# Synchronisation of the VectorE state-recurrence chain: one semaphore per chain link and batch half instead of the shared step counter, with the decay product moved earlier

A Trainium2 kernel in raw Bass, reviewed for correctness before it was run.

## The reference

~~~python
import numpy as np
import jax
import jax.numpy as jnp
def _softmax(x, axis=-1):
    return jax.nn.softmax(x, axis=axis)
def _gelu(x):
    return jax.nn.gelu(x, approximate=True)
def _silu(x):
    return jax.nn.silu(x)
def _sigmoid(x):
    return jax.nn.sigmoid(x)
def _layernorm(x, axis=-1, eps=1e-05):
    m = jnp.mean(x, axis=axis, keepdims=True)
    v = jnp.var(x, axis=axis, keepdims=True)
    return (x - m) / jnp.sqrt(v + eps)
def _scatter_add(tgt, idx, src, axis=0):
    return tgt.at[idx].add(src)
def _segment_sum(src, seg, n):
    return jax.ops.segment_sum(src, seg, n)
kernel_name = 'mk_seq_postln_d1_jaxref_r8_bbe017'
def setup_inputs(seed: int=0):
    np.random.seed(seed)
    _w = jnp.asarray
    def _L0_attn_setup():
        import jax, jax.numpy as jnp
        import numpy as np
        B, L, D_IN, D_OUT, H = (4, 256, 128, 128, 16)
        DH = D_OUT // H
        EPS = 1e-06
        def _rmsnorm(x, w):
            var = jnp.mean(jnp.square(x), axis=-1, keepdims=True)
            return x * jax.lax.rsqrt(var + EPS) * w
        key = jax.random.key(seed)
        ks = jax.random.split(key, 12)
        s_in = 1.0 / np.sqrt(D_IN)
        s_out = 1.0 / np.sqrt(D_OUT)
        return {'x': jax.random.normal(ks[0], (B, L, D_IN), jnp.float32), 'Wq': jax.random.normal(ks[1], (D_OUT, D_IN), jnp.float32) * s_in, 'Wk': jax.random.normal(ks[2], (D_OUT, D_IN), jnp.float32) * s_in, 'Wv': jax.random.normal(ks[3], (D_OUT, D_IN), jnp.float32) * s_in, 'Wg': jax.random.normal(ks[4], (D_OUT, D_IN), jnp.float32) * s_in, 'Wb': jax.random.normal(ks[5], (D_OUT, D_IN), jnp.float32) * s_in, 'Wa': jax.random.normal(ks[6], (H, D_IN), jnp.float32) * s_in, 'dt_bias': jnp.ones((H,), jnp.float32), 'A_log': jnp.log(jax.random.uniform(ks[7], (H,), jnp.float32, 0.001, 16.0)), 'norm_w': jnp.ones((DH,), jnp.float32), 'Wo': jax.random.normal(ks[8], (D_OUT, D_OUT), jnp.float32) * s_out, 'bo': jnp.zeros((D_OUT,), jnp.float32)}
    _L0_attn_in = _L0_attn_setup()
    def _L0_ffn_setup():
        import jax, jax.numpy as jnp
        import numpy as np
        S, B, H, I, E = (64, 2, 128, 352, 8)
        key = jax.random.key(seed)
        ks = jax.random.split(key, 5)
        return {'hidden_states': jax.random.normal(ks[0], (S, B, H), dtype=jnp.float32), 'router_w': jax.random.normal(ks[1], (E, H), dtype=jnp.float32) * 0.02, 'gate_w': jax.random.normal(ks[2], (E, I, H), dtype=jnp.float32) * 0.02, 'up_w': jax.random.normal(ks[3], (E, I, H), dtype=jnp.float32) * 0.02, 'down_w': jax.random.normal(ks[4], (E, H, I), dtype=jnp.float32) * 0.02}
    _L0_ffn_in = _L0_ffn_setup()
    _d = {'L0_attn_x': _L0_attn_in['x'], 'L0_attn_Wq': _L0_attn_in['Wq'], 'L0_attn_Wk': _L0_attn_in['Wk'], 'L0_attn_Wv': _L0_attn_in['Wv'], 'L0_attn_Wg': _L0_attn_in['Wg'], 'L0_attn_Wb': _L0_attn_in['Wb'], 'L0_attn_Wa': _L0_attn_in['Wa'], 'L0_attn_dt_bias': _L0_attn_in['dt_bias'], 'L0_attn_A_log': _L0_attn_in['A_log'], 'L0_attn_norm_w': _L0_attn_in['norm_w'], 'L0_attn_Wo': _L0_attn_in['Wo'], 'L0_attn_bo': _L0_attn_in['bo'], 'L0_ffn_router_w': _L0_ffn_in['router_w'], 'L0_ffn_gate_w': _L0_ffn_in['gate_w'], 'L0_ffn_up_w': _L0_ffn_in['up_w'], 'L0_ffn_down_w': _L0_ffn_in['down_w']}
    _x0 = _d['L0_attn_x']
    _d['L0_attn_x'] = jax.random.normal(jax.random.fold_in(jax.random.key(seed), 1), (16, 512, 128), dtype=_x0.dtype)
    del _x0
    return _d
def reference(L0_attn_x, L0_attn_Wq, L0_attn_Wk, L0_attn_Wv, L0_attn_Wg, L0_attn_Wb, L0_attn_Wa, L0_attn_dt_bias, L0_attn_A_log, L0_attn_norm_w, L0_attn_Wo, L0_attn_bo, L0_ffn_router_w, L0_ffn_gate_w, L0_ffn_up_w, L0_ffn_down_w):
    def _L0_attn_ref(x, Wq, Wk, Wv, Wg, Wb, Wa, dt_bias, A_log, norm_w, Wo, bo):
        import jax, jax.numpy as jnp
        import numpy as np
        B, L, D_IN, D_OUT, H = (4, 256, 128, 128, 16)
        DH = D_OUT // H
        EPS = 1e-06
        def _rmsnorm(x, w):
            var = jnp.mean(jnp.square(x), axis=-1, keepdims=True)
            return x * jax.lax.rsqrt(var + EPS) * w
        b, l, _ = x.shape
        q = (x @ Wq.T).reshape(b, l, H, DH)
        k = (x @ Wk.T).reshape(b, l, H, DH)
        v = (x @ Wv.T).reshape(b, l, H, DH)
        gate = (x @ Wg.T).reshape(b, l, H, DH)
        beta = jax.nn.sigmoid(x @ Wb.T).reshape(b, l, H, DH)
        alpha = jnp.exp(-jnp.exp(A_log)[None, None, :] * jax.nn.softplus(x @ Wa.T + dt_bias))
        q = q / jnp.linalg.norm(q, axis=-1, keepdims=True) / np.sqrt(DH)
        k = k / jnp.linalg.norm(k, axis=-1, keepdims=True)
        def step(S, inp):
            k_t, q_t, v_t, beta_t, a_t = inp
            S = S * a_t[..., None, None]
            kv_mem = jnp.einsum('bhd,bhde->bhe', k_t, S)
            delta = (v_t - kv_mem) * beta_t
            S = S + k_t[..., :, None] * delta[..., None, :]
            y_t = jnp.einsum('bhd,bhde->bhe', q_t, S)
            return (S, y_t)
        tfirst = lambda a: jnp.moveaxis(a, 1, 0)
        S0 = jnp.zeros((b, H, DH, DH), x.dtype)
        _, ys = jax.lax.scan(step, S0, (tfirst(k), tfirst(q), tfirst(v), tfirst(beta), tfirst(alpha)))
        ys = jnp.moveaxis(ys, 0, 1)
        ctx = _rmsnorm(ys, norm_w) * jax.nn.silu(gate)
        ctx = ctx.reshape(b, l, D_OUT)
        return ctx @ Wo.T + bo
    def _L0_ffn_ref(hidden_states, router_w, gate_w, up_w, down_w):
        import jax, jax.numpy as jnp
        import numpy as np
        S, B, H, I, E = (64, 2, 128, 352, 8)
        router_logits = jnp.einsum('sbh,eh->sbe', hidden_states, router_w)
        routing_indices = jnp.argmax(router_logits, axis=-1)
        out = jnp.zeros_like(hidden_states)
        for e in range(E):
            mask = (routing_indices == e)[..., None]
            xe = jnp.where(mask, hidden_states, 0.0)
            g = jnp.einsum('sbh,ih->sbi', xe, gate_w[e])
            u = jnp.einsum('sbh,ih->sbi', xe, up_w[e])
            ye = jnp.einsum('sbi,hi->sbh', jax.nn.silu(g) * u, down_w[e])
            out = out + jnp.where(mask, ye, 0.0)
        return out
    x = L0_attn_x
    x = _layernorm(x + _L0_attn_ref(x, L0_attn_Wq, L0_attn_Wk, L0_attn_Wv, L0_attn_Wg, L0_attn_Wb, L0_attn_Wa, L0_attn_dt_bias, L0_attn_A_log, L0_attn_norm_w, L0_attn_Wo, L0_attn_bo), axis=-1)
    x = _layernorm(x + _L0_ffn_ref(x, L0_ffn_router_w, L0_ffn_gate_w, L0_ffn_up_w, L0_ffn_down_w), axis=-1)
    return x
_drawn_inputs = setup_inputs
def setup_inputs(seed=0):
    import zlib
    import numpy as np
    out = dict(_drawn_inputs(seed))
    spreads = {'L0_attn_dt_bias': (1.0, 0.6), 'L0_attn_norm_w': (1.0, 0.2), 'L0_attn_bo': (0.0, 0.1)}
    factors = {'L0_ffn_router_w': 6.232,
     'L0_ffn_gate_w': 5.903,
     'L0_ffn_up_w': 5.862,
     'L0_ffn_down_w': 5.863}
    for name, (base, spread) in spreads.items():
        noise = np.random.default_rng([zlib.crc32(name.encode()), seed]).standard_normal(out[name].shape)
        drawn = base * np.exp(spread * noise) if base else spread * noise
        out[name] = jnp.asarray(drawn.astype(out[name].dtype))
    for name, factor in factors.items():
        out[name] = (out[name] * factor).astype(out[name].dtype)
    return out
~~~

## The kernel before

This version passed the check below.

Parts that the change does not touch are left out, as marked.

~~~python
from contextlib import ExitStack
import concourse.bass as bass
from concourse import mybir
F32 = mybir.dt.float32
I32 = mybir.dt.int32
ALU = mybir.AluOpType
ACT = mybir.ActivationFunctionType
AX = mybir.AxisListType.X
P = 128
NB, L, D = 16, 512, 128
H, DH = 16, 8
T, C = 32, 4
NW, NCH = L // T, T // C
WN = NB * T
NN = NB * NCH
TW = WN // P
NT = NW * TW
E, I = 8, 352
IC = (I + P - 1) // P
MT = NT + E
LN_EPS, RMS_EPS = 1e-5, 1e-6
PRE_ONLY, FIRST, FULL, LAST, POST_ONLY = range(5)
HAS_PRE = (True, True, True, False, False)
HAS_CHAIN = (False, True, True, True, False)
HAS_POST = (False, False, True, True, True)
# ... lines 26 to 33 left out
class Steps:
    def __init__(self, sem):
        self.sem, self.order, self.kind = sem, {}, None
    def count(self, kind):
        return len(self.order[kind])
    def value(self, label, kind, body):
        at = self.order[kind].index(label) + 1
        if kind == PRE_ONLY:
# ... lines 42 to 48 left out
        return (body - 1) * self.count(FULL) + at
def kind_of(win, first, last):
    return FIRST if first else LAST if last else FULL
def block_kernel(nc, t):
    ctx = ExitStack()
    with ctx:
        def sb(name, shape, dt=F32):
            return ctx.enter_context(nc.sbuf_tensor(name, shape, dt))
        def sem(name):
            return ctx.enter_context(nc.semaphore(name))
# ... lines 59 to 90 left out
        def sa(name, shape):
            return att.enter_context(nc.sbuf_tensor(name, shape, F32))
# ... lines 93 to 116 left out
        S = two_a("S", [P, NB, DH])
# ... lines 118 to 128 left out
        psum = ctx.enter_context(nc.psum_tensor("banks", [P, 8, WN], F32))
# ... lines 130 to 141 left out
        U = 4
# ... lines 143 to 180 left out
        def attention_done(eng):
            for st, last in ((pe, "router"), (act, "logits"), (pool, "ln_shift"), (dve, f"mv{TW - 1}")):
                eng.wait_ge(st.sem, st.value(last, POST_ONLY, NW))
        def route(eng):
            v, n = nc.vector, 0
            def link(ins):
                nonlocal n
                n += 1
                ins.then_inc(s_route, 1)
                eng.wait_ge(s_route, n)
            def over_t(x):
# ... lines 192 to 240 left out
        def finish_sync(eng):
# ... lines 242 to 250 left out
            def stage(i, u, more):
                tile = i * U + u
                eng.wait_ge(s_y, tile + 1)
                eng.dma_start(t["y_sorted"][bass.ds(tile * P, P), :], ys[u][:, :]).then_inc(s_ys[u], 16)
                if not isinstance(i, int) or i == 0:
                    eng.wait_ge(s_xturn, tile + 1)
                    load(tile + U, u)
            sorted_tiles(eng, stage)
            def out(i, par):
                eng.wait_ge(s_norm, 4 * (i * 2 + par) + 4)
                eng.dma_start(t["out"][bass.ds(i * 2 + par, 1), :, :].rearrange("o p n -> (o p) n"),
                              out_y[par][:, :, :].rearrange("p i d -> p (i d)")).then_inc(s_out[par], 16)
            token_windows(eng, out)
            for par in range(2):
                eng.wait_ge(s_out[par], 16 * (NW // 2))
        def finish_pe(eng):
            attention_done(eng)
# ... lines 268 to 287 left out
            def h_turn(i, u):
# ... lines 289 to 291 left out
                for c in range(IC):
                    last = tr(hturn_ps[:, c * P:(c + 1) * P], hid[par][:, c * P:(c + 1) * P], ident[:, :])
                last.then_inc(s_hturn, 1)
            def down(i, u):
                tile, par = i * U + u, u % 2
# ... lines 297 to 299 left out
                for c in range(IC):
                    last = mm(down_ps[:, 0:D], hid_t[par][:, c, :],
                              down_we[:, c, :, :].rearrange("p e d -> p (e d)")[:, bass.ds(at, D)],
                              start=(c == 0), stop=(c == IC - 1))
                last.then_inc(s_down, 1)
            def stage(i, u, more):
                j, w = (i, u + 1) if u < U - 1 else (i + 1, 0)
                if more:
                    x_turn(j, w)
# ... lines 309 to 315 left out
        def finish_act(eng):
            attention_done(eng)
            A = nc.scalar.activation
# ... lines 319 to 333 left out
            def stage(i, u, more):
                j, w = (i, u + 1) if u < U - 1 else (i + 1, 0)
                if more:
                    x_copy(j, w)
# ... lines 338 to 350 left out
        def finish_pool(eng):
# ... lines 352 to 358 left out
            for u in range(U):
                eng.wait_ge(s_ys[u], 16 * (MT // U))
            for w in range(NW):
                if w >= 2:
                    eng.wait_ge(s_sum, w - 1)
# ... lines 364 to 366 left out
        def finish_dve(eng):
            attention_done(eng)
            v = nc.vector
            assert route(eng) == n_route_all
            for par in range(2):
                v.memset(hid[par][:, I:IC * P], 0.0).then_inc(s_pad2, 1)
            eng.wait_ge(s_pad2, 2)
            def hidden(i, u):
# ... lines 375 to 377 left out
                at_least(eng, s_hturn, tile - 1)
                v.tensor_tensor(hid[par][:, 0:I], u_ps[par][:, 0:I], silu[par][:, :], ALU.mult).then_inc(s_hid, 1)
            def y_copy(i, u):
                eng.wait_ge(s_down, i * U + u + 1)
                at_least(eng, s_ys[u], i * 16)
                v.tensor_copy(ys[u][:, :], down_ps[:, 0:D]).then_inc(s_y, 1)
            def stage(i, u, more):
                j, w = (i, u + 1) if u < U - 1 else (i + 1, 0)
                if more:
                    hidden(j, w)
# ... lines 388 to 390 left out
            def norm(i, par):
                w = i * 2 + par
                eng.wait_ge(s_back[par], 16 * TW * (i + 1))
                v.tensor_tensor(res_y[par][:, :, :], back_y[par][:, :, :], x1_all[:, bass.ds(w * TW, TW), :], ALU.add) \
                    .then_inc(s_sum, 1)
                eng.wait_ge(s_sum, w + 1)
                for k in range(TW):
                    v.bn_stats(stats[:, k, :], res_y[par][:, k, :]).then_inc(s_stat, 1)
                eng.wait_ge(s_stat, TW * (w + 1))
                v.tensor_copy(settle[:, :], ones[:, 0:1])
                for k in range(TW):
                    v.bn_aggr(mv[:, k, :], stats[:, k, :]).then_inc(s_var, 1)
                eng.wait_ge(s_rstd, 2 * w + 2)
                at_least(eng, s_out[par], 16 * i)
                for k in range(TW):
                    v.tensor_scalar(out_y[par][:, k, :], res_y[par][:, k, :], mv[:, k, 0:1], rstd[:, k:k + 1],
                                    ALU.subtract, ALU.mult).then_inc(s_norm, 1)
                eng.wait_ge(s_norm, TW * (w + 1))
            token_windows(eng, norm)
        block = ctx.enter_context(nc.Block())
        def slots(tile):
            return tile.rearrange("p (n j) -> p j n", j=C)
        def chunk_jb(tile, c):
            return tile.rearrange("p (b c j) -> p c j b", c=NCH, j=C)[:, c, :, :]
        def slot_chunk(tile, c):
            return tile[:, :, :].rearrange("p s (b c) -> p c s b", c=NCH)[:, c, :, :]
        def rep_chunk(tile, c, order):
            return tile[:, :, :].rearrange("p d (b c j) -> p c d b j", c=NCH, j=C)[:, c, :, :, :] \
                .rearrange(f"p d b j -> p {order}")
        class Body:
            def __init__(self, steps, eng, kind, win, dry):
                self.steps, self.eng, self.kind, self.win, self.dry = steps, eng, kind, win, dry
                if dry:
                    steps.order[kind] = []
                self.at = 0
            def step(self, label, ins):
                if self.dry:
                    self.steps.order[self.kind].append(label)
                else:
                    assert self.steps.order[self.kind][self.at] == label
                    ins().then_inc(self.steps.sem, 1)
                self.at += 1
            def wait(self, steps, label, back=0):
                if self.dry:
                    return
                kind, body = self.kind, self.win.w
                if back:
                    n = body if isinstance(body, int) else None
                    if n is None:
                        kind = FULL
                    else:
                        m = n - back
                        kind = PRE_ONLY if m == -1 else FIRST if m == 0 else LAST if m == NW - 1 else FULL
                        if m < -1:
                            return
                if label not in steps.order[kind]:
                    return
                self.eng.wait_ge(steps.sem, steps.value(label, kind, body - back))
            def own(self):
                if self.dry or not self.at:
                    return
                label = self.steps.order[self.kind][self.at - 1]
                self.eng.wait_ge(self.steps.sem, self.steps.value(label, self.kind, self.win.w))
            def dma(self, sems, win, per=16):
                if not self.dry:
                    self.eng.wait_ge(sems[win.par], (win.i + 1) * per)
            def dma1(self, s, win, per=16):
                if not self.dry:
                    self.eng.wait_ge(s, (win.w + 1) * per)
        def pe_body(b):
            w = b.win
            pre, chain, post = HAS_PRE[b.kind], HAS_CHAIN[b.kind], HAS_POST[b.kind]
            nxt, prv = w.shift(1), w.shift(-1)
            mm, tr = nc.tensor.matmul, nc.tensor.transpose
            def project(label, n, out, bias=False):
                def go():
                    if bias:
                        mm(out, dt_row[:, :], ones_row[:, :], start=True, stop=False)
                    return mm(out, w_proj[:, n, :], x_ct[nxt.par][:, :], start=not bias, stop=True)
                b.step(label, go)
            def head_sum(label, src, out, ready, by=heads):
                b.wait(*ready)
                b.step(label, lambda: mm(out[:, 0:src.shape[1]], by[:, :], src, start=True, stop=True))
            def y_chunks(m):
                b.wait(pool, f"q_prod{2 * m + 1}")
                if m == 0:
                    b.wait(act, "y_sq", back=1)
                    b.wait(dve, "y_n", back=1)
                out = y_ps[w.par].rearrange("p (j b c) -> p c j b", j=C, c=NCH)[:, 2 * m:2 * m + 2, :, :]
                def go():
                    for d in range(DH):
                        i = mm(out, ident[:, :], q_prod[m % 2][:, d, :, :, :], start=(m == 0 and d == 0), stop=(d == DH - 1),
                               skip_group_check=True)
                    return i
                b.step(f"y{m}", go)
            def y_deltas():
# ... lines 487 to 495 left out
                b.step("y", go)
            def soft_sum(n, label):
                if n == 0:
                    b.wait(act, "zbg_ln")
                if n == 2:
                    b.wait(act, "gate_g")
                def go():
                    mm(zbg_ps[:, n, :], ident[:, :], zbg_r[:, n, :], start=True, stop=False)
                    return mm(zbg_ps[:, n, :], ident[:, :], zbg_a[:, n, :], start=False, stop=True)
                b.step(label, go)
            def y_mean():
                b.wait(act, "y_sq")
                b.wait(act, "logits", back=1)
                b.step("ms", lambda: mm(post_ps, heads_mean[:, :], y_sq[:, :], start=True, stop=True))
            def out_proj():
                if not b.dry:
                    b.dma(s_xtc, prv)
                b.wait(act, "rms")
                b.step("res", lambda: mm(post_ps, ident[:, :], x_tc[:, :], start=True, stop=False, skip_group_check=True))
                b.wait(pool, "ctx")
                def go():
                    mm(post_ps, ones[0:1, :], bias_o[0:1, :], start=False, stop=False, skip_group_check=True)
                    for i in range(TW):
                        last = mm(post_ps[:, i * D:(i + 1) * D], ctx_t[:, i * P:(i + 1) * P], w_o[:, :],
                                  start=False, stop=True, skip_group_check=True)
                    return last
                b.step("attn", go)
            def turn():
                b.wait(act, f"x1_{TW - 1}")
                def go():
                    for i in range(TW):
                        last = tr(post_ps[:, i * P:(i + 1) * P], x1[:, i, :], ident[:, :])
                    return last
                b.step("turn", go)
            def router():
                b.wait(act, "x1_ct")
                def go():
                    for i in range(TW):
                        last = mm(post_ps[:, i * E:(i + 1) * E], x1_ct[:, i, :], w_r[:, :], start=True, stop=True)
                    return last
                b.step("router", go)
            qkf = qk[:, :, :].rearrange("p s n -> p (s n)")
            kkf = kk.rearrange("p s n -> p (s n)")
            if pre:
                if not b.dry:
                    b.dma(s_xct, nxt)
                b.wait(dve, "akk_far", back=1)
                project("k", 1, kq_ps[:, 0, :])
                project("q", 0, kq_ps[:, 1, :])
                b.wait(dve, "aqk_far", back=1)
                b.wait(act, "aqk_same", back=1)
                project("z", 5, zbg_ps[:, 0, :], True)
# ... lines 548 to 575 left out
            if pre:
                b.wait(act, "g_sig")
                b.wait(dve, "beta_v")
                head_sum("qk_same", qkf[:, 0:4 * NN], zbg_ps[:, 0, :], (pool, "qk_same"))
                head_sum("qk_near", qkf[:, 4 * NN:7 * NN], zbg_ps[:, 1, :], (pool, "qk_near"))
# ... lines 581 to 588 left out
        def act_body(b):
            w = b.win
            pre, post = HAS_PRE[b.kind], HAS_POST[b.kind]
            nxt, prv = w.shift(1), w.shift(-1)
            A = nc.scalar.activation
            if pre:
                b.wait(pool, "pre_end", back=1)
                b.wait(dve, "aqk_far", back=1)
                b.wait(pe, "qk_far", back=1)
                b.wait(act, "to_end2", back=1)
                if not b.dry and not (isinstance(w.w, int) and w.w < 0):
                    b.dma1(s_kout, w)
                    b.dma1(s_qout, w)
# ... lines 602 to 607 left out
                b.own()
                b.step("zbg_exp", lambda: A(zbg_a[:, :, :], zbg_a[:, :, :], ACT.Exp, scale=-1.0))
                b.own()
                b.step("zbg_ln", lambda: A(zbg_a[:, :, :], zbg_a[:, :, :], ACT.Ln, bias=1.0))
                b.step("gate_g", lambda: A(gate_in[:, :], zbg_ps[:, 2, :], ACT.Copy, scale=norm_w[:, 0:1]))
                b.wait(pe, "nq")
                b.step("kq_ln", lambda: A(kq_sq[:, :, :], kq_ps, ACT.Ln))
                b.own()
                b.step("kq_r", lambda: A(kq_sq[:, :, :], kq_sq[:, :, :], ACT.Exp, scale=-0.5))
            if post:
                b.wait(pe, "y")
                b.wait(dve, "y_n", back=1)
                b.wait(pe, "router", back=1)
                b.step("y_sq", lambda: A(y_sq[:, :], y_ps[prv.par], ACT.Square))
            if pre:
                b.wait(pe, "z_sum")
                b.step("alpha", lambda: A(alpha, zbg_ps[:, 0, :], ACT.Exp, scale=neg_a[:, 0:1]))
                b.wait(pe, "b_sum")
                b.step("beta", lambda: A(beta, zbg_ps[:, 1, :], ACT.Exp, scale=-1.0))
                b.wait(pe, "g_sum")
                b.step("g_sig", lambda: A(g_sig, zbg_ps[:, 2, :], ACT.Exp, scale=-1.0))
                b.wait(dve, "S7_1", back=1)
                b.wait(act, "alpha")
                b.step("gam0", lambda: A(slots(gam[nxt.par])[:, 0, :], slots(alpha)[:, 0, :], ACT.Copy))
                b.step("to_end2", lambda: A(to_end[nxt.par][:, 2, :], slots(alpha)[:, 3, :], ACT.Copy))
            if post:
                b.wait(pe, "ms")
                b.step("rms", lambda: A(y_sq[:, :], post_ps, ACT.Ln, bias=rms_eps[:, 0:1]))
                b.own()
                b.step("rms_r", lambda: A(y_sq[:, :], y_sq[:, :], ACT.Exp, scale=-0.5))
            if pre:
                b.wait(pool, "far2")
                b.step("to_end1", lambda: A(to_end[nxt.par][:, 1, :], far[:, 1, :], ACT.Copy))
                b.step("to_end0", lambda: A(to_end[nxt.par][:, 0, :], far[:, 2, :], ACT.Copy))
            if post:
                b.wait(dve, f"mv{TW - 1}")
                b.wait(act, f"x1_{TW - 1}", back=1)
                b.step("ln_ln", lambda: A(rstd[:, :], mv[:, :, 1], ACT.Ln, bias=ln_eps[:, 0:1]))
                b.own()
                b.step("ln_r", lambda: A(rstd[:, :], rstd[:, :], ACT.Exp, scale=-0.5))
                b.wait(pool, "ln_shift")
                b.wait(pool, "ctx")
                b.wait(pe, "turn", back=1)
                b.wait(act, "x1_keep", back=1)
                for i in range(TW):
                    b.step(f"x1_{i}", lambda: A(x1[:, i, :], post_ps[:, i * D:(i + 1) * D], ACT.Identity,
                                                bias=shift[:, i:i + 1], scale=rstd[:, i:i + 1]))
                b.wait(dve, "y_n")
                at = prv.w * TW
                b.own()
                b.step("x1_keep", lambda: A(x1_all[:, bass.ds(at, TW), :], x1[:, :, :], ACT.Copy))
                b.wait(pe, "turn")
                b.step("x1_ct", lambda: A(x1_ct, post_ps.rearrange("p (i n) -> p i n", i=TW), ACT.Copy))
            if pre:
                b.wait(pe, "qk_same")
                b.step("aqk_same", lambda: A(aqk[nxt.par][:, 0:4, :].rearrange("p s n -> p (s n)"), zbg_ps[:, 0, :], ACT.Copy))
            if post:
                b.wait(pe, "router")
                b.step("logits", lambda: A(logits[:, bass.ds(at, TW), :],
                                           post_ps[:, 0:TW * E].rearrange("p (i e) -> p i e", i=TW), ACT.Copy))
        def pool_body(b):
            w = b.win
            pre, chain, post = HAS_PRE[b.kind], HAS_CHAIN[b.kind], HAS_POST[b.kind]
            nxt, prv = w.shift(1), w.shift(-1)
            tt = nc.gpsimd.tensor_tensor
            def mul(label, out, x, y, op=ALU.mult):
                b.step(label, lambda: tt(out, x, y, op))
            def q_times_s(c):
                if c == 0:
                    if not b.dry:
                        b.dma(s_qrep, w)
                    b.wait(dve, "S7_1", back=1)
                else:
                    b.wait(dve, f"S{c - 1}_1")
                if c == 0:
                    b.wait(pe, "y2", back=1)
                if c == 2:
                    b.wait(pe, "y3", back=1)
                if c >= 4 and c % 2 == 0:
                    b.wait(pe, f"y{c // 2 - 2}")
                s = S[c % 2][:, :, :].rearrange("p b d -> p d b").unsqueeze(2).to_broadcast([P, DH, C, NB])
                mul(f"q_prod{c}", q_prod[c // 2 % 2][:, :, c % 2, :, :], s, rep_chunk(q_rep[w.par], c, "d j b"))
            if post:
                b.wait(dve, "sub2_7_1", back=1)
                b.wait(pe, "qk_far", back=1)
                dl, aq, at = delta[prv.par], aqk[prv.par], 0
                for d in range(C):
                    mul(f"y_prod{d}", y_prod[:, at:at + C - d, :], aq[:, at:at + C - d, :], dl[:, 0:C - d, :])
                    at += C - d
            if chain:
                q_times_s(0)
                q_times_s(1)
            if pre:
                b.wait(act, "kq_r")
                mul("kq_n", kq_s[:, :, :], kq_s[:, :, :], kq_sq[:, :, :])
            if chain:
                q_times_s(2)
            if pre:
                al, bt = slots(alpha), slots(beta)
                gm = slots(gam[nxt.par])
                b.wait(act, "gam0")
                mul("far0", far[:, 0:2, :], al[:, 2:4, :], al[:, 1:3, :])
                mul("gam1", gm[:, 1, :], al[:, 0, :], al[:, 1, :])
                b.own()
                mul("far2", far[:, 2, :], far[:, 1, :], al[:, 1, :])
# ... lines 713 to 715 left out
                b.own()
                mul("q_gam", q_scaled, q_s, gam[nxt.par][:, :])
            if post:
                b.wait(dve, "y_n")
                b.wait(pe, "attn", back=1)
                mul("ctx", slots(ctx_t[:, :]), y_n.rearrange("p (j n) -> p j n", j=C), slots(gate[prv.par][:, :]))
# ... lines 722 to 735 left out
            if pre:
# ... lines 737 to 740 left out
                mul("qk_far2", qk[:, 9, :], qn[:, 3, :], kn[:, 0, :])
                mul("beta_gam", beta_gam[nxt.par][:, :], beta, gam[nxt.par][:, :])
            if chain:
                q_times_s(5)
# ... lines 745 to 755 left out
                mul("pre_end", gate[nxt.par][:, :], gate_in[:, :], g_sig)
            if chain:
                q_times_s(7)
        def dve_body(b):
            w = b.win
            pre, chain, post = HAS_PRE[b.kind], HAS_CHAIN[b.kind], HAS_POST[b.kind]
            nxt, prv = w.shift(1), w.shift(-1)
            v = nc.vector
            HB = NB // 2
            def half_chunk(c, h):
                bs = slice(h * HB, (h + 1) * HB)
                kr, dl = k_rep[w.par], slot_chunk(delta[w.par], c)[:, :, bs]
                s_in, s_out = S[c % 2][:, bs, :], S[(c + 1) % 2][:, bs, :]
                up, ks_h, tri_h, de = upd[:, bs, :, :], ks[:, :, bs], tri[:, :, bs], d_end[:, :, bs]
                n = C * HB * DH
                at = h * HB * DH * (C + 1)
                flat = upd[:, :, :, :].rearrange("p b d s -> p (b d s)")[:, at:at + n]
                prod = flat.rearrange("p (j b d) -> p j b d", j=C, b=HB)
                def rep(order):
                    return k_rep[w.par][:, :, :].rearrange("p d (b c j) -> p c d b j", c=NCH, j=C)[:, c, :, bs, :] \
                        .rearrange(f"p d b j -> p {order}")
                yield f"k_prod{c}_{h}", lambda: v.tensor_tensor(
                    prod, s_in.unsqueeze(1).to_broadcast([P, C, HB, DH]), rep("j b d"), ALU.mult)
                yield f"k_sum{c}_{h}", lambda: v.tensor_reduce(ks_h, prod, AX, ALU.add)
                yield f"k_gam{c}_{h}", lambda: v.tensor_tensor(ks_h, ks_h, chunk_jb(beta_gam[w.par][:, :], c)[:, :, bs], ALU.mult)
                yield f"rhs{c}_{h}", lambda: v.tensor_tensor(dl, chunk_jb(beta_v[w.par][:, :], c)[:, :, bs], ks_h, ALU.subtract)
                for s in range(C - 1):
                    m = C - 1 - s
                    a = slot_chunk(akk[w.par], c)[:, s:s + C * (m - 1) + 1:C, bs]
                    yield f"tri{s}_{c}_{h}", lambda: v.tensor_tensor(
                        tri_h[:, 0:m, :], a, dl[:, s:s + 1, :].to_broadcast([P, m, HB]), ALU.mult)
                    yield f"sub{s}_{c}_{h}", lambda: v.tensor_tensor(dl[:, s + 1:C, :], dl[:, s + 1:C, :], tri_h[:, 0:m, :], ALU.subtract)
                yield f"decay{c}_{h}", lambda: v.tensor_tensor(
                    up[:, :, :, C], s_in,
                    chunk_jb(gam[w.par][:, :], c)[:, C - 1, bs].unsqueeze(2).to_broadcast([P, HB, DH]), ALU.mult)
                yield f"d_end{c}_{h}", lambda: v.tensor_tensor(de, dl, slot_chunk(to_end[w.par], c)[:, :, bs], ALU.mult)
                yield f"upd{c}_{h}", lambda: v.tensor_tensor(
                    up[:, :, :, 0:C], rep("b d j"),
                    de.rearrange("p j b -> p b j").unsqueeze(2).to_broadcast([P, HB, DH, C]), ALU.mult)
                yield f"S{c}_{h}", lambda: v.tensor_reduce(s_out, up, AX, ALU.add)
            last = {}
            def chunk(c):
                if c == 0:
                    if not b.dry:
                        b.dma(s_krep, w)
                    b.wait(pool, "beta_gam", back=1)
                    b.wait(act, "to_end0", back=1)
                    b.wait(pool, "y_prod3", back=1)
                    b.wait(dve, "akk_far", back=1)
                    b.wait(dve, "beta_v", back=1)
                for pair in zip(half_chunk(c, 0), half_chunk(c, 1)):
                    for h, (label, ins) in enumerate(pair):
                        if label.startswith("S"):
                            b.wait(*((pool, f"q_prod{c - 1}") if c else (pool, "q_prod7")), back=0 if c else 1)
                        if h in last:
                            b.wait(dve, last[h])
                        else:
                            b.wait(dve, f"S7_{h}", back=1)
                        b.step(label, ins)
                        last[h] = label
            if chain:
                chunk(0)
                chunk(1)
                chunk(2)
            if pre:
                b.wait(act, "beta")
                b.wait(pe, "v")
                b.wait(dve, "rhs7_1", back=1)
                b.step("beta_v", lambda: v.tensor_tensor(beta_v[nxt.par][:, :], zbg_ps[:, 0, :], beta, ALU.mult))
            if post:
                b.wait(act, "rms_r")
                b.wait(pe, "y")
                b.wait(act, "x1_keep", back=1)
                b.wait(pe, "turn", back=1)
                b.step("y_n", lambda: v.tensor_tensor(y_n, y_ps[prv.par], y_sq[:, :], ALU.mult))
            if chain:
                chunk(3)
                chunk(4)
            if post:
                b.wait(pe, "attn")
                b.wait(act, "ln_ln", back=1)
                for i in range(TW):
                    b.step(f"stats{i}", lambda: v.bn_stats(stats[:, i, :], post_ps[:, i * D:(i + 1) * D]))
            if chain:
                chunk(5)
            if post:
                if not chain:
                    b.own()
                for i in range(TW):
                    b.step(f"mv{i}", lambda: v.bn_aggr(mv[:, i, :], stats[:, i, :]))
            if pre:
                ak, aq = akk[nxt.par], aqk[nxt.par]
                def r3(bank):
                    return bank[:, 0:3 * NN].rearrange("p (s n) -> p s n", s=3)
                near, away = r3(kq_ps[:, 0, :]), r3(kq_ps[:, 1, :])
                b.wait(pe, "kk_near")
                b.wait(pool, "beta_far2")
                b.step("akk_near", lambda: v.tensor_tensor(ak[:, 0:3, :], near, beta_near, ALU.mult))
                b.wait(pe, "kk_far")
                b.step("akk_far2", lambda: v.tensor_tensor(ak[:, 8, :], away[:, 2, :], beta_far[:, 2, :], ALU.mult))
                b.step("akk_far", lambda: v.tensor_tensor(ak[:, 4:6, :], away[:, 0:2, :], beta_far[:, 0:2, :], ALU.mult))
            if chain:
                chunk(6)
                chunk(7)
            if pre:
                b.wait(pe, "qk_near")
                b.wait(pool, "y_prod3")
                b.step("aqk_near", lambda: v.tensor_tensor(aq[:, 4:7, :], r3(zbg_ps[:, 1, :]), slots(alpha)[:, 1:4, :], ALU.mult))
                b.wait(pe, "qk_far")
                b.step("aqk_far", lambda: v.tensor_tensor(aq[:, 7:10, :], r3(zbg_ps[:, 2, :]), far[:, :, :], ALU.mult))
        def sp_body(b):
            w = b.win
            pre, chain, post = HAS_PRE[b.kind], HAS_CHAIN[b.kind], HAS_POST[b.kind]
            nxt, prv, far2 = w.shift(1), w.shift(-1), w.shift(2)
            e = b.eng
            if chain:
                if not (isinstance(w.w, int) and w.w + 2 >= NW):
                    b.wait(pe, "v", back=1)
                    e.dma_start(x_ct[w.par][:, :], t["x_ct"][:, bass.ds(far2.w, 1), :].rearrange("p o n -> p (o n)")) \
                        .then_inc(s_xct[w.par], 16)
            if pre:
                if not (isinstance(w.w, int) and w.w <= 0):
                    b.dma(s_krep, prv)
                    b.dma(s_qrep, prv)
# ... lines 880 to 882 left out
                e.dma_start(t["q_dram"][nxt.par], q_scaled).then_inc(s_qout, 16)
                for name, dst, s_out, s_rep in (("k_dram", k_rep, s_kout, s_krep), ("q_dram", q_rep, s_qout, s_qrep)):
                    b.dma1(s_out, nxt)
                    src = t[name][nxt.par].rearrange("(h d) n -> h (d n)", d=DH).unsqueeze(1).to_broadcast([H, DH, DH * WN])
                    e.dma_start(dst[nxt.par][:, :, :].rearrange("p d n -> p (d n)"), src).then_inc(s_rep[nxt.par], 16)
            if chain:
# ... lines 889 to 891 left out
        def windows(steps, eng, body, setup):
            def run(kind, win):
                body(Body(steps, eng, kind, win, False))
            setup(eng)
            run(PRE_ONLY, Win(-1, 1))
            run(FIRST, Win(0, 0))
            run(FULL, Win(0, 1))
            with eng.Fori(1, NW // 2 - 1) as i:
                run(FULL, Win(i, 0))
                run(FULL, Win(i, 1))
            run(FULL, Win(NW // 2 - 1, 0))
            run(LAST, Win(NW // 2 - 1, 1))
            run(POST_ONLY, Win(NW // 2, 0))
        for steps, body in ((pe, pe_body), (act, act_body), (pool, pool_body), (dve, dve_body)):
            for kind in range(5):
                body(Body(steps, None, kind, Win(0, 0), True))
# ... lines 908 to 914 left out
        def _(eng):
            def setup(e):
# ... lines 917 to 920 left out
                e.dma_start(dt_in[:, :], t["dt_bias"].rearrange("(o h) -> o h", o=1)).then_inc(s_const, 16)
                e.dma_start(neg_a[:, :], t["A_log"].rearrange("(h o) -> h o", o=1).unsqueeze(1).to_broadcast([H, DH, 1])).then_inc(s_const, 16)
                e.dma_start(norm_w[:, :], t["norm_w"].rearrange("(d o) -> d o", o=1).unsqueeze(0).to_broadcast([H, DH, 1])).then_inc(s_const, 16)
                e.dma_start(bias_o[:, :].rearrange("o (i n) -> o i n", n=D), t["bo"].rearrange("(o n) -> o n", o=1).unsqueeze(1).to_broadcast([1, TW, D])).then_inc(s_const, 16)
                e.wait_ge(s_setup, n_setup)
                e.dma_start(t["x_sorted"].rearrange("(m p) d -> p m d", p=P),
                            zero[:, :].unsqueeze(1).to_broadcast([P, MT, D])).then_inc(s_pad, 16)
            windows(Steps(None), eng, sp_body, setup)
            finish_sync(eng)
# ... lines 930 to 955 left out
        def _(eng):
            def setup(e):
                for n in range(2):
                    nc.vector.memset(S[n][:, :, :], 0.0).then_inc(s_setup, 1)
                    nc.vector.memset(to_end[n][:, C - 1, :], 1.0).then_inc(s_setup, 1)
                nc.vector.memset(zero[:, :], 0.0).then_inc(s_setup, 1)
                nc.vector.memset(ones_row[:, :], 1.0).then_inc(s_setup, 1)
# ... lines 963 to 966 left out
                for row, src in ((w_proj[:, 5, :], w_a[:, :]), (dt_row[:, :], dt_in[:, :])):
                    nc.vector.tensor_scalar(row.rearrange("p (h d) -> p h d", d=DH),
                                            src.unsqueeze(2).to_broadcast([src.shape[0], H, DH]), -1.0, None,
                                            ALU.mult).then_inc(s_setup, 1)
                e.wait_ge(s_setup, n_setup)
            windows(dve, eng, dve_body, setup)
            finish_dve(eng)
def kernel(**inputs):
# ... lines 975 to 981 left out
    chan = _np.arange(P)
    same_head = (chan[:, None] // DH == chan[None, :] // DH).astype(f)
    down = _np.zeros((E, IC * P, D), a["L0_ffn_down_w"].dtype)
    down[:, :I, :] = a["L0_ffn_down_w"].transpose(0, 2, 1)
    arrays = {
        "x_ct": x.reshape(NB, NW, T, D).transpose(3, 1, 0, 2).reshape(D, NW, WN),
        "x_tc": x.reshape(TW, NB // TW, NW, T, D).transpose(2, 1, 3, 0, 4).reshape(NW, P, TW * D),
        "w_q": a["L0_attn_Wq"].T, "w_k": a["L0_attn_Wk"].T, "w_v": a["L0_attn_Wv"].T,
        "w_g": a["L0_attn_Wg"].T, "w_b": a["L0_attn_Wb"].T, "w_a": a["L0_attn_Wa"].T,
# ... lines 991 to 994 left out
        "down_w": down.reshape(E, IC, P, D).transpose(2, 1, 0, 3),
        "ident": _np.eye(P, dtype=f), "heads": same_head, "heads_q": same_head * f(DH), "heads_mean": same_head / f(DH),
        "below": (chan[:, None] < chan[None, :]).astype(f), "ones": _np.ones((P, P), f),
        "iota_e": _np.tile(_np.arange(E, dtype=f), (P, 1)), "iota_t": _np.arange(MT, dtype=f)[None, :],
# ... lines 999 to 1001 left out
    dram = {k: nc.dram_tensor(f"in_{k}", v.shape, _mybir.dt.from_np(v.dtype), kind="ExternalInput").ap()
# ... lines 1003 to 1006 left out
    dram["k_dram"] = [nc.dram_tensor(f"k_dram{n}", (P, WN), F32, kind="Internal").ap() for n in range(2)]
    dram["q_dram"] = [nc.dram_tensor(f"q_dram{n}", (P, WN), F32, kind="Internal").ap() for n in range(2)]
    dram["x_sorted"] = nc.dram_tensor("x_sorted", (MT * P, D), F32, kind="Internal").ap()
    dram["y_sorted"] = nc.dram_tensor("y_sorted", (MT * P, D), F32, kind="Internal").ap()
    dram["out"] = nc.dram_tensor("out_0", (NW, P, TW * D), F32, kind="ExternalOutput").ap()
# ... lines 1012 to 1016 left out
~~~

## The change

The recurrence chain on VectorE used to count every step on one shared `dve` semaphore, so each wait in the loop needed its own computed threshold. The change gives each of the 14 chain links, for each batch half, its own semaphore that counts chunks. Every link wait inside a chunk after the first link can then use the same value, computed once into a register with `to_reg`. `decay` moves up between `k_sum` and `k_gam`, and readers on other engines wait on both halves through the new `Body.link`.

~~~diff
--- before.py
+++ after.py
@@ -416,8 +416,11 @@
             return tile[:, :, :].rearrange("p s (b c) -> p c s b", c=NCH)[:, c, :, :]
         def rep_chunk(tile, c, order):
             return tile[:, :, :].rearrange("p d (b c j) -> p c d b j", c=NCH, j=C)[:, c, :, :, :] \
                 .rearrange(f"p d b j -> p {order}")
+        links = ["k_prod", "k_sum", "decay", "k_gam", "rhs"]
+        links += [f"{m}{j}" for j in range(C - 1) for m in ("tri", "sub")] + ["d_end", "upd", "S"]
+        s_link = {(name, h): sem(f"s_{name}_{h}") for name in links for h in range(2)}
         class Body:
             def __init__(self, steps, eng, kind, win, dry):
                 self.steps, self.eng, self.kind, self.win, self.dry = steps, eng, kind, win, dry
                 if dry:
@@ -445,8 +448,14 @@
                             return
                 if label not in steps.order[kind]:
                     return
                 self.eng.wait_ge(steps.sem, steps.value(label, kind, body - back))
+            def link(self, name, c, back=0):
+                w = self.win.w - back
+                if self.dry or (isinstance(w, int) and not 0 <= w < NW):
+                    return
+                for h in range(2):
+                    self.eng.wait_ge(s_link[name, h], w * NCH + c + 1)
             def own(self):
                 if self.dry or not self.at:
                     return
                 label = self.steps.order[self.kind][self.at - 1]
@@ -625,9 +634,9 @@
                 b.wait(pe, "b_sum")
                 b.step("beta", lambda: A(beta, zbg_ps[:, 1, :], ACT.Exp, scale=-1.0))
                 b.wait(pe, "g_sum")
                 b.step("g_sig", lambda: A(g_sig, zbg_ps[:, 2, :], ACT.Exp, scale=-1.0))
-                b.wait(dve, "S7_1", back=1)
+                b.link("S", NCH - 1, back=1)
                 b.wait(act, "alpha")
                 b.step("gam0", lambda: A(slots(gam[nxt.par])[:, 0, :], slots(alpha)[:, 0, :], ACT.Copy))
                 b.step("to_end2", lambda: A(to_end[nxt.par][:, 2, :], slots(alpha)[:, 3, :], ACT.Copy))
             if post:
@@ -675,11 +684,11 @@
             def q_times_s(c):
                 if c == 0:
                     if not b.dry:
                         b.dma(s_qrep, w)
-                    b.wait(dve, "S7_1", back=1)
+                    b.link("S", NCH - 1, back=1)
                 else:
-                    b.wait(dve, f"S{c - 1}_1")
+                    b.link("S", c - 1)
                 if c == 0:
                     b.wait(pe, "y2", back=1)
                 if c == 2:
                     b.wait(pe, "y3", back=1)
@@ -687,9 +696,9 @@
                     b.wait(pe, f"y{c // 2 - 2}")
                 s = S[c % 2][:, :, :].rearrange("p b d -> p d b").unsqueeze(2).to_broadcast([P, DH, C, NB])
                 mul(f"q_prod{c}", q_prod[c // 2 % 2][:, :, c % 2, :, :], s, rep_chunk(q_rep[w.par], c, "d j b"))
             if post:
-                b.wait(dve, "sub2_7_1", back=1)
+                b.link("sub2", NCH - 1, back=1)
                 b.wait(pe, "qk_far", back=1)
                 dl, aq, at = delta[prv.par], aqk[prv.par], 0
                 for d in range(C):
                     mul(f"y_prod{d}", y_prod[:, at:at + C - d, :], aq[:, at:at + C - d, :], dl[:, 0:C - d, :])
@@ -773,28 +782,27 @@
                 prod = flat.rearrange("p (j b d) -> p j b d", j=C, b=HB)
                 def rep(order):
                     return k_rep[w.par][:, :, :].rearrange("p d (b c j) -> p c d b j", c=NCH, j=C)[:, c, :, bs, :] \
                         .rearrange(f"p d b j -> p {order}")
-                yield f"k_prod{c}_{h}", lambda: v.tensor_tensor(
+                yield "k_prod", lambda: v.tensor_tensor(
                     prod, s_in.unsqueeze(1).to_broadcast([P, C, HB, DH]), rep("j b d"), ALU.mult)
-                yield f"k_sum{c}_{h}", lambda: v.tensor_reduce(ks_h, prod, AX, ALU.add)
-                yield f"k_gam{c}_{h}", lambda: v.tensor_tensor(ks_h, ks_h, chunk_jb(beta_gam[w.par][:, :], c)[:, :, bs], ALU.mult)
-                yield f"rhs{c}_{h}", lambda: v.tensor_tensor(dl, chunk_jb(beta_v[w.par][:, :], c)[:, :, bs], ks_h, ALU.subtract)
+                yield "k_sum", lambda: v.tensor_reduce(ks_h, prod, AX, ALU.add)
+                yield "decay", lambda: v.tensor_tensor(
+                    up[:, :, :, C], s_in,
+                    chunk_jb(gam[w.par][:, :], c)[:, C - 1, bs].unsqueeze(2).to_broadcast([P, HB, DH]), ALU.mult)
+                yield "k_gam", lambda: v.tensor_tensor(ks_h, ks_h, chunk_jb(beta_gam[w.par][:, :], c)[:, :, bs], ALU.mult)
+                yield "rhs", lambda: v.tensor_tensor(dl, chunk_jb(beta_v[w.par][:, :], c)[:, :, bs], ks_h, ALU.subtract)
                 for s in range(C - 1):
                     m = C - 1 - s
                     a = slot_chunk(akk[w.par], c)[:, s:s + C * (m - 1) + 1:C, bs]
-                    yield f"tri{s}_{c}_{h}", lambda: v.tensor_tensor(
+                    yield f"tri{s}", lambda: v.tensor_tensor(
                         tri_h[:, 0:m, :], a, dl[:, s:s + 1, :].to_broadcast([P, m, HB]), ALU.mult)
-                    yield f"sub{s}_{c}_{h}", lambda: v.tensor_tensor(dl[:, s + 1:C, :], dl[:, s + 1:C, :], tri_h[:, 0:m, :], ALU.subtract)
-                yield f"decay{c}_{h}", lambda: v.tensor_tensor(
-                    up[:, :, :, C], s_in,
-                    chunk_jb(gam[w.par][:, :], c)[:, C - 1, bs].unsqueeze(2).to_broadcast([P, HB, DH]), ALU.mult)
-                yield f"d_end{c}_{h}", lambda: v.tensor_tensor(de, dl, slot_chunk(to_end[w.par], c)[:, :, bs], ALU.mult)
-                yield f"upd{c}_{h}", lambda: v.tensor_tensor(
+                    yield f"sub{s}", lambda: v.tensor_tensor(dl[:, s + 1:C, :], dl[:, s + 1:C, :], tri_h[:, 0:m, :], ALU.subtract)
+                yield "d_end", lambda: v.tensor_tensor(de, dl, slot_chunk(to_end[w.par], c)[:, :, bs], ALU.mult)
+                yield "upd", lambda: v.tensor_tensor(
                     up[:, :, :, 0:C], rep("b d j"),
                     de.rearrange("p j b -> p b j").unsqueeze(2).to_broadcast([P, HB, DH, C]), ALU.mult)
-                yield f"S{c}_{h}", lambda: v.tensor_reduce(s_out, up, AX, ALU.add)
-            last = {}
+                yield "S", lambda: v.tensor_reduce(s_out, up, AX, ALU.add)
             def chunk(c):
                 if c == 0:
                     if not b.dry:
                         b.dma(s_krep, w)
@@ -802,26 +810,31 @@
                     b.wait(act, "to_end0", back=1)
                     b.wait(pool, "y_prod3", back=1)
                     b.wait(dve, "akk_far", back=1)
                     b.wait(dve, "beta_v", back=1)
-                for pair in zip(half_chunk(c, 0), half_chunk(c, 1)):
-                    for h, (label, ins) in enumerate(pair):
-                        if label.startswith("S"):
+                before, done = w.w * NCH + c, w.w * NCH + c + 1
+                if not isinstance(before, int) and not b.dry:
+                    before, done = b.eng.to_reg(before), b.eng.to_reg(done)
+                for k, pair in enumerate(zip(half_chunk(c, 0), half_chunk(c, 1))):
+                    for h, (name, ins) in enumerate(pair):
+                        assert name == links[k]
+                        if name == "S":
                             b.wait(*((pool, f"q_prod{c - 1}") if c else (pool, "q_prod7")), back=0 if c else 1)
-                        if h in last:
-                            b.wait(dve, last[h])
-                        else:
-                            b.wait(dve, f"S7_{h}", back=1)
-                        b.step(label, ins)
-                        last[h] = label
+                        if b.dry:
+                            continue
+                        if k:
+                            b.eng.wait_ge(s_link[links[k - 1], h], done)
+                        elif not isinstance(before, int) or before > 0:
+                            b.eng.wait_ge(s_link["S", h], before)
+                        ins().then_inc(s_link[name, h], 1)
             if chain:
                 chunk(0)
                 chunk(1)
                 chunk(2)
             if pre:
                 b.wait(act, "beta")
                 b.wait(pe, "v")
-                b.wait(dve, "rhs7_1", back=1)
+                b.link("rhs", NCH - 1, back=1)
                 b.step("beta_v", lambda: v.tensor_tensor(beta_v[nxt.par][:, :], zbg_ps[:, 0, :], beta, ALU.mult))
             if post:
                 b.wait(act, "rms_r")
                 b.wait(pe, "y")
@@ -836,8 +849,9 @@
                 b.wait(act, "ln_ln", back=1)
                 for i in range(TW):
                     b.step(f"stats{i}", lambda: v.bn_stats(stats[:, i, :], post_ps[:, i * D:(i + 1) * D]))
             if chain:
+                b.wait(dve, f"stats{TW - 1}")
                 chunk(5)
             if post:
                 if not chain:
                     b.own()
~~~

## The check

The check is the build for the chip, then a run in the instruction-level simulator with its race detector on. The run must end, and the outputs must be finite and agree with the reference within bounds. The ways it can end:

A. it passes
B. a data race: two accesses to the same memory (SBUF, PSUM or DRAM) that nothing orders, a PSUM bank conflict among them
C. a semaphore race: a wait that different increments can meet, or an increment or clear that is not ordered with a wait and can change what the wait sees
D. deadlock or hang: instructions wait on each other for ever, whether the build finds the cycle, the simulator stops, or the run times out
E. NaN or inf turns up in an output or on the way
F. wrong values: finite, but they differ from the reference by more than the check allows
G. a read of memory that was never written or still holds another tile's data, or an access out of bounds
H. the build refuses the kernel: no space, an operand or instruction that the hardware rules do not allow, or a check of the builder such as low-precision accumulation
I. the chip stops the program with an error

## The review, before the run

**Counts.** The chain runs in FIRST, FULL and LAST, so for w = 0..15 with 8 chunks each.
- Each link semaphore gets one increment per chunk and ends at 128. After chunk c of window w it holds `w * NCH + c + 1`, which is exactly `done`.
- `before = w * NCH + c` is the previous chunk's `S` count, and it carries across windows: w=1, c=0 waits for 8.
- At w=0, c=0 the wait is skipped. `S` was zeroed in setup, and VectorE waits on `s_setup` there.
- `link(..., back=1)` gives -2 and -1 in PRE_ONLY and FIRST, which return. FULL at w=1 waits for 8 and POST_ONLY at w=16 waits for 128. All are reached.

**Order inside the chain.** VectorE needs a semaphore for a same-engine read after write (Trainium skill, VectorE page). Each link waits on its predecessor in the same half, so older dependencies follow by transitivity.
- `k_gam` now waits on `decay`, and `decay` waited on `k_sum`, so `ks_h` is complete.
- `prod` aliases the start of the half's `upd` region, and `decay` overwrites some of those bytes. Its only reader, `k_sum`, is complete by then.
- `upd` fills columns 0:C and `decay` fills column C. `S` reads both, and both have been waited for. The next `k_prod` waits on `S` before reusing the bytes.
- The halves are disjoint: half 1 starts at `HB*DH*(C+1)`.
- The generator order matches `links`, and the assert checks it.

**Ordering that the shared counter gave for free.**
- `stats` to `mv` used to be covered by chain waits. The new `b.wait(dve, f"stats{TW - 1}")` before chunk 5 replaces them. POST_ONLY keeps `b.own()`, and FIRST has no such label.
- `akk` and `beta_v` into the next window still have explicit `akk_far` and `beta_v` waits in chunk 0.
- Refill of `k_rep`: ACT waits `aqk_far` back=1. VectorE issues that step only after `S7` has waited for `upd` in both halves, so the readers are done before the new k reaches SP.
- `gam` and `to_end` are rewritten after `link("S", 7, back=1)`. `decay` and `d_end` of that window come earlier in the chain.
- The pool's `y_prod` reads `delta` after `sub2` of chunk 7 in both halves. Its `aqk` input is covered by ACT's and PE's `aqk_far` waits. For POST_ONLY it is covered by the `stats3` wait in LAST, whose count includes `aqk_far` of window 14.
- `S` buffers: `q_prod` waits on both halves of `S{c-1}`. `S{c}` waits `q_prod{c-1}`, or last window's `q_prod7` for c=0.

**PSUM.** The chain touches none. `beta_v`, `y_n`, `stats`, `akk_*` and `aqk_*` keep their labels on `dve`, so bank hand-offs are unchanged.

**Deadlock.** Every wait turned into `b.link` names the same producer as before, plus its other half. The only new wait is on VectorE's own earlier `stats`.

**Resources.** 28 semaphores are added against the hardware's 256 per core (skill overview). `to_reg` makes two values per chunk, 32 in the loop body. The old code already put far more symbolic thresholds through registers, though with shorter lives. The semaphores are entered after `nc.Block()` and so leave the stack before it; nothing shown uses them after the engine bodies.

**Numerics.** Same operations on the same operands; only `decay` is issued earlier, with its `gam` input already waited for in chunk 0.

**Least trust.** Two places.
- `Body.wait` silently returns for an unknown label. A wait on a removed name such as `S7_1` in an elided line would vanish. Every visible one was converted.
- Nothing waits on `S` of window 15, chunk 7. Before the attention memory is reused, only `mv3` of POST_ONLY, issued later on VectorE, stands after it. That suffices if VectorE completes in order. The skill's PSUM page calls its queue strict FIFO. The passing version also already relied on in-order increments for back-to-back steps such as `mv3` and `akk_near`.

Chances: A 85%, B 6%, C 2%, D 1%, E 0.5%, F 1%, G 0.5%, H 3.5%, I 0.5%.

Forecast: A

## The result

The version passed the check.

## Which parts matter

Each of these was run through the same check:

- the change without its part at lines 679 to 691 (from `b.wait(dve, "S7_1", back=1)`) of the kernel before: failed with a data race ("RaceCondition: Single-core race (core 0) / WRITE(S1) without proper synchronization with prior op READ(S1) which is Pool instruction #26, but this WRITE is only synchronized with Pool instructions through #23. / Prior Instruction I-2759 :  PL TensorTensor out=[dt.float32@q_prod0_set+64:[[1024, 128], [128, 8], [1, 64]]] in=[dt.float32@S1_set:[[128, 128], [1, 8], [0, 4], [8, 16]], dt.float32@q_rep0_set+4:[[4096, 128], [512, 8], [1, 4], [32, 16]]] op=AluOpType.mult  update:S[s_pool]++1")
- the change without its part at lines 785 to 815 (from `yield f"tri{s}_{c}_{h}", lambda: v.tensor_tensor(`) of the kernel before: failed with a data race ("RaceCondition: Single-core race (core 0) / READ(upd) without proper synchronization with prior op WRITE(upd) which is DVE instruction #19, but this READ is only synchronized with DVE instructions through #18. / Prior Instruction I-3756 : DVE TensorTensor out=[dt.float32@upd_set+320:[[640, 128], [1, 256]]] in=[dt.float32@S0_set+64:[[128, 128], [0, 4], [1, 64]], dt.float32@k_rep0_set+256:[[4096, 128], [1, 4], [32, 8], [512, 8]]] op=AluOpType.mult  update:S[s_dve]++1")

## Why

The version passed, so the account below says which lines carry the ordering.

**Readers of `S` on Pool.** `q_times_s` now calls `b.link("S", c - 1)`, or `b.link("S", NCH - 1, back=1)` for c = 0. The slip here would be to leave the old waits in place. The names `S7_1` and `S{c - 1}_1` are no longer in `steps.order`, and `Body.wait` returns without a word at `if label not in steps.order[kind]`.

The run without this part shows the result: a data race on `S1`. The prior read has `q_rep0_set+4`. One chunk is C = 4 columns in that layout, so this is `q_prod1` of an even window. Later even chunks wait for `q_prod1` or beyond before writing `S1`. The unordered write is therefore chunk 0's `S` of the same window, the very write that `q_prod1` should have waited for.

**Both halves.** The old wait named only half 1. That was enough because one shared counter that has reached half 1's step has counted half 0's step too. With a semaphore per half, half 1's count no longer includes half 0's step, so `link` loops `for h in range(2)`. A version that waits on half 1 alone was not run, so whether in-order completion on VectorE would have covered half 0 is not settled.

**The chain itself.** Names without chunk and half are safe here because the new loop takes its thresholds from chunk arithmetic: `done` is `w.w * NCH + c + 1`, and each semaphore rises once per chunk.

The run without lines 785 to 815 mixes the two schemes: the new bare names `k_prod` and `k_sum` go through the old `b.step` and `b.wait`. `Steps.value` uses `index(label)`, which returns the first match. The reported write is at `upd_set+320`, and 320 = HB·DH·(C+1), so it is half 1. Its `k_rep0_set+256` is 8·32 columns with c = 0, so it is chunk 0's `k_prod`. Half 1's `k_sum` waits for the first `k_prod`, which is half 0's, one step short: "through #18" against "#19". This also shows that the detector demands a wait or an explicit drain between two VectorE instructions when the second reads what the first wrote.

**The moved `decay`.** It writes column C of each `upd` row and so overwrites bytes that `prod` used. `links` places it after `k_sum`, the only reader of `prod`, and its wait is on `k_sum`. `k_gam` then waits on `decay`, so `ks_h` is complete as well. Placing `decay` between `k_prod` and `k_sum` would overwrite products not yet summed (not run).

**`stats` to `mv`.** Waits inside the chain on the shared counter used to cover this pair. `b.wait(dve, f"stats{TW - 1}")` before `chunk(5)` replaces them. Leaving it out was not run. Chunk 5 no longer waits on `dve` in a FULL or LAST body. From `k_sum` on, its link waits are on later VectorE instructions, so without the new line the pair would rest on VectorE completing in order.

**Window ends.** `link` returns for windows outside 0..15. FULL at w = 1 waits for 8, and POST_ONLY waits for 128, the final count.

**What the evidence does not settle.** The ACT wait, the `sub2` wait, the `rhs` wait and the `stats` wait were not removed one at a time; the first run put back the old `sub2_7_1` wait together with the two old `S` waits. The second run shows that the hybrid fails, not that one semaphore per link was needed: the version before passed with one counter. `S` of window 15, chunk 7, is no longer included in any count that `attention_done` waits for. The pass accepts this, but the finish buffers are left out, so whether they share those bytes is not visible.

## On a chip

The last `S` of window 15 has no waiter, and of VectorE's steps `attention_done` names only `mv3`, which is issued later on the same engine. A chip run would have to confirm that this write has landed before any finish code reuses its bytes; this rests on the code alone. No chip run and no timing is shown, so the gain from the new scheme is open too.

## The review in hindsight

The forecast was right. The deciding step was to list the orderings the shared counter had given for free and to find the line that replaces each one, together with the count "After chunk c of window w it holds `w * NCH + c + 1`".

The first place of least trust was well chosen: "`Body.wait` silently returns for an unknown label". The run that keeps the old waits on Pool fails in this way: the reported race is on `q_prod1`, whose old wait names `S0_1`.

Two points were thinner than they could have been. "plus its other half" is mentioned under deadlock, but the reason for the second wait is not given: the shared counter included half 0's step, and half 1's own semaphore does not count it. The review also does not note that the bare names now repeat within a body, while `Steps.value` takes the first `index(label)`. That is safe because the chain no longer registers these names, as `if b.dry: continue` shows. Neither omission changed the outcome.

## What to carry to other kernels

When a shared step counter is split into several semaphores, list every wait that relied on a later count implying earlier steps, and find what now orders each one; one half's semaphore does not count the other half's steps. When labels are renamed or removed, search for every wait by the old name, above all where the wait helper skips unknown labels: one stale group here turned into a data race. If thresholds come from a name lookup, each name must be unique within its list, since the first match gave a wait one step too low.
